# A change to a kernel

A Trainium2 kernel in raw Bass. Each change is traced through the code before it is run; then its result is given, and at the end why.

## The inputs

From the reference program:

~~~python
kernel_name = 'mk_perceiver_d2_seqx_r4_082b63'
~~~

The reference program's inputs, by name, type and shape:

~~~text
x: float32 [8, 64, 512]
ctx_2048: float32 [8, 1601, 512]
itok_BxS_0_1023: int32 [8, 64]
L0_xattn_W_kvc: float32 [512, 128]
L0_xattn_W_dq: float32 [512, 192]
L0_xattn_W_uq: float32 [192, 2048]
L0_xattn_W_qr: float32 [192, 1024]
L0_xattn_W_uk: float32 [128, 2048]
L0_xattn_W_kr: float32 [128, 64]
L0_xattn_W_uv: float32 [128, 2048]
L0_xattn_W_o: float32 [2048, 512]
L0_attn_Wq: float32 [512, 2048]
L0_attn_Wk: float32 [512, 2048]
L0_attn_Wv: float32 [512, 2048]
L0_attn_Wo: float32 [2048, 512]
L0_attn_lambda_init: float32 [16]
L0_ffn_w_gate_up: float32 [4096, 512]
L0_ffn_w_proj: float32 [512, 2048]
L1_xattn_decay: float32 []
L1_xattn_W_in: float32 [512, 512]
L1_xattn_b_in: float32 [512]
L1_xattn_W_out: float32 [512, 512]
L1_xattn_b_out: float32 [512]
L1_xattn_gamma: float32 [512]
L1_xattn_beta: float32 [512]
L1_attn_w_q: float32 [512, 512]
L1_attn_w_k: float32 [128, 512]
L1_attn_w_v: float32 [128, 512]
L1_attn_w_o: float32 [512, 512]
L1_attn_q_gain: float32 [16]
L1_ffn_SU_ug: float32 [512]
L1_ffn_SU_dp: float32 [2048]
L1_ffn_Wscale_ug: float32 [4096]
L1_ffn_Wscale_dp: float32 [512]
L1_ffn_W_up: float32 [2048, 512]
L1_ffn_W_gate: float32 [2048, 512]
L1_ffn_W_down: float32 [512, 2048]
~~~

## The kernel

This version passes the check below. Parts that the changes do not touch are left out, as marked.

~~~python
from contextlib import ExitStack
import numpy as np
import concourse.bass as bass
from concourse import mybir
F32 = mybir.dt.float32
F32R = mybir.dt.float32r
BF16 = mybir.dt.bfloat16
F16 = mybir.dt.float16
I32 = mybir.dt.int32
ALU = mybir.AluOpType
ACT = mybir.ActivationFunctionType
AX = mybir.AxisListType
P = 128
B, S, D = 8, 64, 512
N = B * S
M = N // P
C = D // P
# ... lines 18 to 21 left out
LAT, QC, ROPE = 128, 192, 64
H, HD = 16, 128
PAIRS = H // 2
# ... lines 25 to 30 left out
class Chain:
    def __init__(self, eng, sem):
        self.eng, self.sem, self.n, self.base = eng, sem, 0, 0
# ... lines 34 to 37 left out
    def wait(self, back=0):
        self.eng.wait_ge(self.sem, self.base + (self.n - back))
    def loop(self, start, end, body):
        with self.eng.Fori(start, end) as i:
# ... lines 42 to 72 left out
class Core:
    def __init__(self, nc, ctx, dram):
# ... lines 75 to 83 left out
        self.raw = [self.raw_all[:, k * 1024:(k + 1) * 1024] for k in range(4)]
        self.wh = [self.sb(f"w_high{k}", [P, 1024], F32R) for k in range(4)]
        self.wl = [self.sb(f"w_low{k}", [P, 1024], F32R) for k in range(4)]
# ... lines 87 to 89 left out
        self.bank = ctx.enter_context(nc.psum_tensor("banks", [P, 8, 512], F32))
        self.raw_full = [self.sem(f"raw_full{k}") for k in range(4)]
        self.split_hi = [self.sem(f"split_hi{k}") for k in range(4)]
        self.split_lo = [self.sem(f"split_lo{k}") for k in range(4)]
# ... lines 94 to 111 left out
    def fill(self, sp, k, n, pieces):
        if not (isinstance(n, int) and n == 1):
            sp.wait_ge(self.split_lo[k], n - 1)
        for dst, src in pieces:
            sp.dma_start(dst, src).then_inc(self.raw_full[k], 16 * (2 // len(pieces)))
    def split_high(self, act, k, n, cols=1024):
        act.wait_ge(self.raw_full[k], n * 32)
        self.nc.scalar.copy(self.wh[k][:, 0:cols], self.raw[k][:, 0:cols]).then_inc(self.split_hi[k], 1)
    def split_low(self, pool, k, n, cols=1024):
        pool.wait_ge(self.split_hi[k], n)
        self.nc.gpsimd.tensor_tensor(self.wl[k][:, 0:cols], self.raw[k][:, 0:cols],
                                     self.wh[k][:, 0:cols].bitcast(F32), ALU.subtract).then_inc(self.split_lo[k], 1)
class Normed:
    def __init__(self, core, scope, name, transposed=True, dt=F32R, xn=None):
        sb = lambda n, shape, dt: scope.enter_context(core.nc.sbuf_tensor(f"{name}_{n}", shape, dt))
        self.xn = sb("xn", [P, M, D], F32) if xn is None else xn
        if transposed:
            self.xTh, self.xTl = sb("xT_high", [P, C, N], dt), sb("xT_low", [P, C, N], dt)
            self.high = self.xTh[:, :, :].bitcast(F32) if dt == F32R else self.xTh[:, :, :]
class LayerNorm:
    def __init__(self, core, to, transposed=True, x=None, banks=2):
        self.to, self.x, self.banks = to, core.x if x is None else x, banks
        self.c, self.u, self.transposed = core, core.lns, transposed
        core.lns += 1
# ... lines 136 to 148 stand in the diff
            ch(nc.vector.bn_aggr(c.mv[:, m, :], c.stats[:, m, :]))
        ch.wait()
        nc.vector.tensor_scalar(c.std[:, 0, :], c.mv[:, :, 1], LN_EPS, None, ALU.add).then_inc(c.ln_var, 1)
        dve.wait_ge(c.ln_std, u + 1)
        ch(nc.vector.reciprocal(c.std[:, 2, :], c.std[:, 1, :]))
        ch.wait()
# ... lines 155 to 160 stand in the diff
                nc.vector.tensor_tensor(self.to.xTl[:, :, m * P:(m + 1) * P],
                                        c.bank[:, m % self.banks, :].rearrange("p (c t) -> p c t", c=C),
                                        self.to.high[:, :, m * P:(m + 1) * P],
                                        ALU.subtract).then_inc(c.ln_lo, 1)
# ... lines 165 to 190 left out
class ContextSums:
# ... lines 192 to 212 left out
    def place_rest(self, scope):
# ... lines 214 to 218 left out
        self.tail, self.part = self.c.raw[3][:, 0:D], self.c.raw[3][:, D:2 * D]
# ... lines 220 to 252 left out
    def vector_series(self, dve, ch):
        v, dec = self.c.nc.vector, self.dec
        dve.wait_ge(self.memsets, 3)
        dve.wait_ge(self.dec_e, 1)
        ch(v.tensor_reduce(self.sel[:, :], self.c.ident[:, :].rearrange("p (j i) -> p i j", j=4)[:, 0:2, :], AX.X, ALU.add))
        ch(v.tensor_scalar(dec[:, 2:3], dec[:, 1:2], 1.0, None, ALU.add))
        ch.wait()
        ch(v.reciprocal(dec[:, 3:4], dec[:, 2:3]))
        ch.wait()
        v.tensor_tensor_scan(self.geo[:, ::-1], dec[:, 3:4].broadcast_to([1, T]), self.ones8[:, 0:1].broadcast_to([1, T]), 0.0, ALU.mult, ALU.add).then_inc(self.geo_ok, 1)
    def vector_total(self, dve, ch):
        v = self.c.nc.vector
        dve.wait_ge(self.geo_ok, 1)
        ch(v.tensor_reduce(self.tot[:, 0, 0:1], self.geo, AX.X, ALU.add))
        ch.wait()
        v.tensor_scalar(self.tot[:, 1, :], self.tot[:, 0, 0:1].broadcast_to([1, B]), 1.0 / T, None, ALU.mult).then_inc(self.geo_ok, 1)
# ... lines 269 to 297 left out
class ContextSummary:
    def __init__(self, core, scope, sums):
        self.c, self.cs = core, sums
# ... lines 301 to 306 left out
    def place(self, scope):
        self.halves = [scope.enter_context(self.c.nc.sbuf_tensor("cy_summary_" + n, [B, D], F32R)) for n in ("high", "low")]
# ... lines 309 to 315 left out
        c, nc, cs = self.c, self.c.nc, self.cs
# ... lines 317 to 333 left out
    def vector(self, dve, f):
        v, cs = self.c.nc.vector, self.cs
        if f == 3:
            dve.wait_ge(self.s_done, 1)
            v.tensor_copy(self.stT[:, :, :], self.c.bank[:, 4, 0:C * B].rearrange("p (c b) -> p c b", c=C)).then_inc(cs.s_out, 1)
        if f == 5:
            v.tensor_copy(self.onehot[:, :], self.c.onehot[:, :]).then_inc(cs.s_out, 1)
        if f == 9:
            dve.wait_ge(self.s_done, 2)
            v.tensor_tensor(cs.summary[:, :], self.c.bank[0:B, 5, :], self.bias[1][:, :], ALU.add).then_inc(cs.s_out, 1)
        if f == 10:
            dve.wait_ge(cs.s_out, 3)
            v.tensor_copy(self.halves[0][:, :], cs.summary[:, :]).then_inc(cs.s_out, 1)
        if f == 11:
            dve.wait_ge(cs.s_out, 4)
            v.tensor_tensor(self.halves[1][:, :], cs.summary[:, :], self.halves[0][:, :].bitcast(F32), ALU.subtract).then_inc(cs.s_out, 1)
# ... lines 350 to 359 left out
    def vector(self, dve, ch, g, a, b):
        self.variance(ch, a, b)
        self.inverse(dve, ch, g, a, b)
# ... lines 363 to 380 left out
class SummaryAttention:
    def __init__(self, core, cs, cy, roots):
        self.c, self.cs, self.cy, self.roots = core, cs, cy, roots
# ... lines 384 to 405 left out
    def vector(self, dve, ch):
        c, v, rt, y = self.c, self.c.nc.vector, self.roots, self.y
        rt.vector(dve, ch, 0, 0, M)
        def first(m):
            dve.wait_ge(self.rows_done, m + 1)
            v.scalar_tensor_tensor(y[:, m, :], c.x[:, m, :], rt.inv(m), c.bank[:, m, :], ALU.mult, ALU.add).then_inc(self.y_ok, 1)
        def first_stats(m):
            dve.wait_ge(self.y_ok, m + 1)
            rt.stats(ch, m, y[:, m, :])
        first(0)
        for m in range(1, M):
            first(m)
            first_stats(m - 1)
        first_stats(M - 1)
        rt.vector(dve, ch, 1, 0, M)
        dve.wait_ge(self.in_, 32)
        def scaled(m):
            v.scalar_tensor_tensor(y[:, m, :], y[:, m, :], rt.mean(m), self.gb[:, 0, :], ALU.subtract, ALU.mult).then_inc(self.z_ok, 1)
        def added(m):
            dve.wait_ge(self.z_ok, m + 1)
            dve.wait_ge(self.x_beta, m + 1)
            v.scalar_tensor_tensor(c.x[:, m, :], y[:, m, :], rt.inv(m), c.x[:, m, :], ALU.mult, ALU.add).then_inc(self.x_ok, 1)
        def second_stats(m):
            dve.wait_ge(self.x_ok, m + 1)
            rt.stats(ch, m, c.x[:, m, :])
        for n in range(M + 2):
            if n < M:
                scaled(n)
            if 0 < n <= M:
                added(n - 1)
            if n > 1:
                second_stats(n - 2)
        rt.vector(dve, ch, 2, 0, M)
class WindowAttention:
    G, TG = N // 8, 8
    R4 = 4
    KEYS = WIN * 8
    UNITS = M * 3
# ... lines 444 to 449 left out
    def __init__(self, core, scope, ctxsum):
        self.c, self.cs = core, ctxsum
# ... lines 452 to 454 left out
        with ExitStack() as three:
            self.to = Normed(core, three, "wa")
            self.ln = LayerNorm(core, self.to, banks=4)
# ... lines 458 to 466 left out
        self.wkvc = small("wkvc", [P, C, LAT], F32)
# ... lines 468 to 472 left out
        self.seg8 = small("seg8", [8, self.G], I32)
        self.seg8f = small("seg8f", [8, 2, self.G], F32)
        self.rep = small("rep", [8, P], F32)
        self.g = small("g", [P, 6, self.G], F32)
        self.jrow = small("jrow", [P, WIN], F32)
        self.vb = small("vb", [P, self.G, WIN], F32)
# ... lines 479 to 483 left out
        with ExitStack() as one:
# ... lines 485 to 489 left out
            self.vt = a("vt", [P, self.G, WIN], F32)
# ... lines 491 to 517 left out
        self.in_, self.seg_f, self.idx_ok = sem("in_"), sem("seg_f"), sem("idx_ok")
# ... lines 519 to 522 left out
        self.qc_lo, self.g_done, self.cm_done, self.cm_out = sem("qc_lo"), sem("g_done"), sem("cm_done"), sem("cm_out")
        self.s_read = sem("s_read")
        self.qn_done, self.qn_hi, self.qn_lo, self.qr_done, self.qr_mul, self.qr_sum = (
            sem("qn_done"), sem("qn_hi"), sem("qn_lo"), sem("qr_done"), sem("qr_mul"), sem("qr_sum"))
# ... lines 527 to 532 left out
        self.y_done, self.y_add, self.cs_in, self.kst_out, self.qr_add = (
            sem("y_done"), sem("y_add"), sem("cs_in"), sem("kst_out"), sem("qr_add"))
        self.f = list(core.fills)
        for k, n in enumerate((1 + PAIRS + PAIRS // 2, PAIRS + PAIRS // 2, 1 + PAIRS + PAIRS // 2, PAIRS // 2)):
# ... lines 537 to 543 stand in the diff
        return (3, self.f[3] + 1 + i) if k == 0 else (1, self.f[1] + 1 + PAIRS + i)
    def output_rounds(self, eng, body):
        for k in range(2):
            body(0, k, k)
        with eng.Fori(1, PAIRS // 2 - 1) as i:
# ... lines 549 to 557 left out
    def sync(self, sp):
        c, d, nc = self.c, self.c.dram, self.c.nc
        f = self.f
        c.fill(sp, 2, f[2] + 1, [(c.raw[2][:, 0:C * 2 * P].rearrange("p (c n) -> p c n", c=C),
                                  d["L0_xattn_W_dq"].rearrange("(c p) n -> p c n", p=P))])
        kvc = d["L0_xattn_W_kvc"].rearrange("(c p) n -> p c n", p=P)
        c.fill(sp, 0, f[0] + 1, [(c.raw[0][:, 0:C * LAT].rearrange("p (c n) -> p c n", c=C), kvc)])
        with nc.allow_non_contiguous_dma(reason="512 ids"):
            sp.dma_start(self.seg8[:, :], d["itok"].rearrange("(g t) -> t g", t=8)).then_inc(self.in_, 16)
        for t, n in ((self.rep, "rep8"), (self.jrow, "jrow"), (self.wkr, "L0_xattn_W_kr")):
# ... lines 568 to 570 left out
        def load(i):
            c.fill(sp, 0, f[0] + 2 + i, [(c.raw[0][:, 0:3 * HD], d["L0_xattn_W_uq"][i, :, :])])
            src = d["L0_xattn_W_qr"][:, i * 2 * ROPE:(i + 1) * 2 * ROPE]
            c.fill(sp, 1, f[1] + 1 + i, [(c.raw[1][:, 0:2 * ROPE], src[0:P, :]), (c.raw[1][:, 2 * ROPE:4 * ROPE], src[QC - P:QC, :])])
            c.fill(sp, 2, f[2] + 2 + i, [(c.raw[2][:, 0:2 * LAT], d["L0_xattn_W_uk"][i, :, :])])
# ... lines 576 to 584 left out
        sp.wait_ge(self.kc_done, self.UNITS - 1)
# ... lines 586 to 596 left out
        def values(i, k):
            slot, n = self.slot_v(k, i)
            c.fill(sp, slot, n, [(c.raw[slot][:, 0:2 * HD], d["L0_xattn_W_uv"][:, bass.ds(i * 4 * HD + k * 2 * HD, 2 * HD)])])
        def outs(i, k):
            slot, n = self.slot_y(k, i)
            c.fill(sp, slot, n, [(c.raw[slot][:, :].rearrange("p (h n) -> p h n", h=2),
# ... lines 603 to 616 left out
    def gpsimd(self, pool, ch):
# ... lines 618 to 627 left out
        def rotate(m, a):
            kr, ro, tb = (t.rearrange("p j (a r) -> p j a r", a=2) for t in (self.kr_in[m % 2][:, :, :], self.kr[3][:, :, :], self.tab[:, M - 1 - m, :, :]))
            t1, t2 = self.kr[1][:, :, :], self.kr[2][:, :, :]
            if a == 0:
                pool.wait_ge(self.kr_out, 3 * m + 3)
            ch(nc.gpsimd.tensor_tensor(t1, kr[:, :, a, :], tb[:, :, 0, :], ALU.mult))
            ch(nc.gpsimd.tensor_tensor(t2, kr[:, :, 1 - a, :], tb[:, :, 1, :], ALU.mult))
            ch.wait()
            if m:
                pool.wait_ge(self.rt_done, 3 * m)
            nc.gpsimd.tensor_tensor(ro[:, :, a, :], t1, t2, ALU.add if a else ALU.subtract).then_inc(self.rot, 1)
            pool.wait_ge(self.rot, 2 * m + a + 1)
        def low(k, i):
            c.split_low(pool, k, f[k] + (k == 0) + 1 + i, (3 * HD, 4 * ROPE)[k])
# ... lines 642 to 646 left out
        for m in range(M):
            if m + 2 < M:
                gather(m + 2)
            if m == M - 1:
# ... lines 651 to 664 stand in the diff
            if i < PAIRS - 1:
                pool.wait_ge(self.qr_mul, 5 * i + 5)
                t1, t2 = self.t1[i % 2][:, :], self.t2[i % 2][:, :]
                nc.gpsimd.tensor_tensor(t1, t1, t2, ALU.add).then_inc(self.qr_add, 1)
        for k in range(2):
            c.split_low(pool, *self.slot_v(k, 0), 2 * HD)
        c.split_low(pool, *self.slot_y(0, 0))
        def outputs(i, k, n):
            if n < PAIRS - 2:
                c.split_low(pool, *self.slot_v(k, i + 1), 2 * HD)
            if n < PAIRS - 1:
                c.split_low(pool, *self.slot_y(1 - k, i + k))
        self.output_rounds(pool, outputs)
    def scalar_weights(self, act):
        self.c.split_high(act, 2, self.f[2] + 1, C * 2 * P)
        self.c.split_high(act, 0, self.f[0] + 1, C * LAT)
    def scalar(self, act):
        c, nc = self.c, self.c.nc
        f = self.f
        high = lambda k, i: c.split_high(act, k, f[k] + (k == 0) + 1 + i, (3 * HD, 4 * ROPE)[k])
# ... lines 685 to 697 left out
        def rope_out(u):
            m, j0 = u // 3, 3 * (u % 3)
            act.wait_ge(self.rt_done, u + 1)
            rows = slice(m // 2 * ROPE, m // 2 * ROPE + ROPE)
            for j in range(3):
                ins = nc.scalar.copy(self.krT[rows, m % 2, :, j0 + j, :], c.bank[0:ROPE, self.rope_bank(u), j * P:(j + 1) * P].rearrange("p (g t) -> p g t", t=8))
            ins.then_inc(self.rt_out, 1)
        for u in range(self.UNITS):
# ... lines 706 to 712 left out
            if u >= 6:
                rope_out(u - 6)
            if u:
                keys_out(u - 1)
            if u == 6:
# ... lines 718 to 729 stand in the diff
                for half in range(2):
                    nc.scalar.copy(self.qr[half * ROPE:(half + 1) * ROPE, :, i * 2 + h],
                                   self.t1[i % 2][h * ROPE:(h + 1) * ROPE, half * (N // 2):(half + 1) * (N // 2)]).then_inc(self.qr_sum, 1)
        for i in range(PAIRS):
            if i:
                act.wait_ge(self.qa_done, 2 * i)
                c.split_high(act, 2, f[2] + 2 + i, 2 * LAT)
# ... lines 737 to 750 stand in the diff
            nc.scalar.copy(self.qa[:, :, i * 2], c.bank[:, 4, :]).then_inc(self.qa_out, 1)
        act.wait_ge(self.qa_done, 2 * PAIRS)
        R = self.G // 4
# ... lines 754 to 810 left out
    def segments(self, dve, ch):
        v = self.c.nc.vector
        dve.wait_ge(self.in_, 16 * 6)
        ch(v.tensor_copy(self.seg8f[:, 0, :].rearrange("t (r a e) -> t r a e", a=2, e=2), self.seg8[:, :].rearrange("t (a r e) -> t r a e", a=2, e=2)))
        ch.wait()
        v.tensor_scalar(self.seg8f[:, 1, :], self.seg8f[:, 0, :], -float(2 * WIN), float(T + 2 * WIN), ALU.max, ALU.min).then_inc(self.seg_f, 1)
    def group_masks(self, dve, ch):
        v, g = self.c.nc.vector, self.g
        top = float(T - WIN)
        dve.wait_ge(self.g_done, 1)
        v.tensor_copy(g[:, 0, :], self.c.bank[:, 7, 0:self.G]).then_inc(self.g_out, 1)
        dve.wait_ge(self.g_out, 1)
        ch(v.tensor_scalar(g[:, 1, :], g[:, 0, :], -float(WIN - 1), top, ALU.add, ALU.min))
        ch.wait()
        ch(v.tensor_scalar(g[:, 2, :], g[:, 1, :], 0.0, None, ALU.max))
        ch.wait()
        ch(v.tensor_tensor(g[:, 3, :], g[:, 0, :], g[:, 2, :], ALU.subtract))
        ch.wait()
        ch(v.tensor_scalar(g[:, 4, :], g[:, 3, :], -float(WIN - 1), None, ALU.add))
        ch(v.tensor_scalar(g[:, 0, :], g[:, 3, :], 0.0, None, ALU.is_ge))
        ch.wait()
        ch(v.tensor_scalar(g[:, 1, :], g[:, 4, :], float(WIN - 1), None, ALU.is_le))
        ch.wait()
        ch(v.tensor_tensor(g[:, 5, :], g[:, 0, :], g[:, 1, :], ALU.mult))
    def key_masks(self, dve, ch):
        v, g = self.c.nc.vector, self.g
        wide = lambda a: a.unsqueeze(2).broadcast_to([P, self.G, WIN])
# ... lines 838 to 843 stand in the diff
        ch(v.tensor_scalar(self.vb[:, :, :], self.vt[:, :, :], -1.0, -NEG, ALU.add, ALU.mult))
    def empty_windows(self, dve, ch):
        v = self.c.nc.vector
        dve.wait_ge(self.cs_in, 16 * 4)
        ch(v.tensor_copy(self.segs[:, :], self.segb[:, :]))
        ch.wait()
# ... lines 850 to 864 stand in the diff
        def keys_low(u):
            for j in range(3):
                dve.wait_ge(self.t_hi, 3 * u + j + 1)
                v.tensor_tensor(self.cT[u % 2][1][:, :, j * P:(j + 1) * P], c.bank[:, self.TURN_BANKS[(3 * u + j) % 5], :].rearrange("p (c t) -> p c t", c=C),
                                self.cT[u % 2][0][:, :, j * P:(j + 1) * P].bitcast(F32), ALU.subtract).then_inc(self.t_lo, 1)
        keys_low(0)
        for u in range(self.UNITS):
            if u + 1 < self.UNITS:
                keys_low(u + 1)
            dve.wait_ge(self.kc_done, u + 1)
            if u:
# ... lines 876 to 888 stand in the diff
                dve.wait_ge(self.qn_hi, 2 * i + h + 1)
                v.tensor_tensor(self.qn[1][h][:, :], c.bank[:, h, :], self.qn[0][h][:, :].bitcast(F32), ALU.subtract).then_inc(self.qn_lo, 1)
        for i in range(PAIRS):
            if i < PAIRS - 1:
                queries_low(i)
            dve.wait_ge(self.qr_done, i + 1)
# ... lines 895 to 920 left out
        R = self.G // 4
# ... lines 922 to 924 left out
        for r in range(R + 2):
            if r < R:
# ... lines 927 to 939 left out
                v.tensor_tensor(s[:, :, :], s[:, :, :], mx[:, 0, :].unsqueeze(2).broadcast_to([P, 4, self.KEYS]), ALU.subtract).then_inc(self.s_sub, 1)
# ... lines 941 to 964 left out
        def low(i, k):
            for h in range(2):
                dve.wait_ge(self.oh_, 4 * i + 2 * k + h + 1)
                v.tensor_tensor(self.on[k][1][h][:, :], self.qa[:, :, i * 4 + k * 2 + h], self.on[k][0][h][:, :].bitcast(F32), ALU.subtract).then_inc(self.ol_, 1)
        low(0, 0)
        def outputs(i, k, n):
            if n < PAIRS - 1:
                low(i + k, 1 - k)
            for h in range(2):
                dve.wait_ge(self.v_hi, 4 * i + 2 * k + h + 1)
                v.tensor_tensor(self.vo[k][1][h][:, :], c.bank[:, 2 * k + h, :], self.vo[k][0][h][:, :].bitcast(F32), ALU.subtract).then_inc(self.v_lo, 1)
# ... lines 976 to 981 left out
    def tensor(self, pe):
        c, nc = self.c, self.c.nc
        f, K8 = self.f, self.KEYS
        self.ln.tensor(pe)
        pe.wait_ge(c.ln_lo, M * self.ln.t + M)
        pe.wait_ge(c.split_lo[2], f[2] + 1)
        for n in range(2):
            cols = lambda t: t[:, n * P:n * P + P]
            w = [t[:, 0:C * 2 * P].rearrange("p (c n) -> p c n", c=C) for t in (c.wh[2], c.wl[2])]
# ... lines 991 to 1007 left out
        def compress(u):
            pe.wait_ge(self.t_lo, 3 * u + 3)
            if u:
                pe.wait_ge(self.kst_out, u)
            w = [t[:, 0:C * LAT].rearrange("p (c n) -> p c n", c=C) for t in (c.wh[0], c.wl[0])]
            for j in range(C):
                ins = mm3(nc, c.bank[:, 0, 0:3 * P], (w[0][:, j, :], w[1][:, j, :]), tuple(t[:, j, :] for t in self.cT[u % 2]), j == 0, j == C - 1)
            ins.then_inc(self.kc_done, 1)
        def rope_keys(u):
            pe.wait_ge(self.kst_out, u + 1)
            if u:
                pe.wait_ge(self.kr_out, u)
            for j in range(3):
                ins = nc.tensor.matmul(c.bank[:, 1, j * ROPE:(j + 1) * ROPE], self.kst[:, j, :], self.wkr[:, :], start=True, stop=True)
            ins.then_inc(self.kr_done, 1)
# ... lines 1023 to 1035 stand in the diff
            if u + 1 < self.UNITS:
# ... lines 1037 to 1044 stand in the diff
                turn(u + 1, (2,))
# ... lines 1046 to 1053 stand in the diff
            if i:
                pe.wait_ge(self.qr_mul, 5 * i)
            w = c.wh[1], c.wl[1]
            mm3(nc, c.bank[:, 2, :], tuple(t[:, 0:2 * ROPE] for t in w), tuple(t[:, 0, :] for t in self.qc), True, False)
            mm3(nc, c.bank[:, 2, :], tuple(t[64:P, 2 * ROPE:4 * ROPE] for t in w), tuple(t[64:P, 1, :] for t in self.qc), False, True).then_inc(self.qr_done, 1)
        for i in range(PAIRS):
            if i == 0:
                pe.wait_ge(self.kst_out, self.UNITS)
                pe.wait_ge(self.kr_out, self.UNITS)
                pe.wait_ge(self.kc_out, self.UNITS)
            if i == PAIRS - 1:
                rope_queries(i)
            pe.wait_ge(c.split_lo[0], f[0] + 2 + i)
            w = c.wh[0], c.wl[0]
# ... lines 1068 to 1076 left out
            if i in (1, 2, 3):
                rope_turn(8 + i)
            if i == 0:
                pe.wait_ge(self.rt_out, 9)
            if i == 4:
                pe.wait_ge(self.rt_out, self.UNITS)
# ... lines 1083 to 1090 left out
            pe.wait_ge(c.split_lo[2], f[2] + 2 + i)
            for h in range(2):
# ... lines 1093 to 1095 left out
                cols = slice(h * LAT, (h + 1) * LAT)
                mm3(nc, c.bank[:, 4 + h, :], (c.wh[2][:, cols], c.wl[2][:, cols]), (self.qn[0][h][:, :], self.qn[1][h][:, :]), True, True).then_inc(self.qa_done, 1)
        self.cs.tensor_chunk(pe, 2, 0, 3)
        self.cs.tensor_chunk(pe, 2, 1, 3)
        R = self.G // 4
# ... lines 1101 to 1109 left out
        def sums(r):
            for b, k in self.ROUND_SUMS.get(r, ()):
# ... lines 1112 to 1116 left out
        for r in range(R + 2):
# ... lines 1118 to 1124 left out
            if r < R:
                if r:
                    pe.wait_ge(self.s_read, r)
                for e in range(2):
                    groups = [a * (self.G // 2) + 2 * r + e for a in range(2)]
# ... lines 1130 to 1135 left out
                    if e == 0:
                        sums(r)
# ... lines 1138 to 1140 left out
                for q in range(4):
                    g = q // 2 * (self.G // 2) + 2 * r + q % 2
# ... lines 1143 to 1163 left out
        def values(i, k, n):
            slot, fill = self.slot_v(k, i)
            pe.wait_ge(c.split_lo[slot], fill)
            for h in range(2):
# ... lines 1168 to 1171 left out
                mm3(nc, c.bank[:, 2 * k + h, :], (c.wh[slot][:, cols], c.wl[slot][:, cols]), tuple(part[h][:, :] for part in self.on[k]), True, True).then_inc(self.v_done, 1)
        def outputs(i, k, n):
# ... lines 1174 to 1176 left out
            pe.wait_ge(c.split_lo[slot], fill)
            pe.wait_ge(self.v_lo, 4 * i + 2 * k + 2)
            for m in range(M):
                for h in range(2):
                    ins = mm3(nc, c.bank[:, 4 + m, :], tuple(part[h][:, m * P:(m + 1) * P] for part in self.vo[k]),
                              tuple(t[:, h * D:(h + 1) * D] for t in (c.wh[slot], c.wl[slot])), n == 0 and h == 0, n == PAIRS - 1 and h == 1)
# ... lines 1183 to 1187 left out
class DiffAttention:
    def __init__(self, core, scope, ternary):
# ... lines 1190 to 1192 left out
        self.to = Normed(core, scope, "da")
        self.ln = LayerNorm(core, self.to, banks=4)
# ... lines 1195 to 1216 left out
    def load(self, sp, i, k):
        c, d = self.c, self.c.dram
        if k < 3:
            src = d[("L0_attn_Wq", "L0_attn_Wk", "L0_attn_Wv")[k]].rearrange("(c p) n -> p c n", p=P)[:, :, i * 2 * HD:(i + 1) * 2 * HD]
            c.fill(sp, k, self.f[k] + 1 + i, [(c.raw[k].rearrange("p (c n) -> p c n", c=C), src)])
        else:
            src = d["L0_attn_Wo"].rearrange("(h p) n -> p h n", p=P)[:, i * 2:i * 2 + 2, :]
            c.fill(sp, k, self.f[k] + 1 + i, [(c.raw[k].rearrange("p (h n) -> p h n", h=2), src)])
# ... lines 1225 to 1249 left out
    def gpsimd_first(self, pool):
        for k in self.FIRST:
            self.c.split_low(pool, k, self.f[k] + 1)
    def gpsimd(self, pool):
# ... lines 1254 to 1257 left out
        for k in (1, 3):
            self.c.split_low(pool, k, self.f[k] + 1)
    def scalar_first(self, act):
        for k in self.FIRST:
            self.c.split_high(act, k, self.f[k] + 1)
        self.ln.scalar_ready(act)
    def scalar(self, act):
        c, nc, tw = self.c, self.c.nc, self.tw
        self.ln.scalar_std(act)
        c.split_high(act, 1, self.f[1] + 1)
        self.ln.scalar_turned(act)
# ... lines 1269 to 1360 left out
    def vector(self, dve, ch, following):
# ... lines 1362 to 1371 left out
        def low(k, n):
            dve.wait_ge(c.split_hi[k], n)
            v.tensor_tensor(c.wl[k][:, :], c.raw[k][:, :], c.wh[k][:, :].bitcast(F32), ALU.subtract).then_inc(c.split_lo[k], 1)
        def out_low(i):
            for h in range(2):
                dve.wait_ge(self.o_hi, 2 * i + h + 1)
                v.tensor_tensor(self.ol[h][:, :], c.bank[:, 2 + h, :], self.oh[h][:, :].bitcast(F32), ALU.subtract).then_inc(self.o_lo, 1)
        def softmax(i):
# ... lines 1380 to 1384 left out
            for h in range(2):
# ... lines 1386 to 1390 left out
                v.tensor_tensor(s[:, :, :], s[:, :, :], mx[:, :].unsqueeze(2).broadcast_to([P, 8, S]), ALU.subtract).then_inc(self.s_sub, 1)
# ... lines 1392 to 1407 left out
        for i in range(PAIRS):
# ... lines 1409 to 1412 left out
            if not last:
                low(0, self.f[0] + 2 + i)
            tw.vector_quantise(dve, ch, 3 * i + 1)
            softmax(i)
            if not last:
                low(1, self.f[1] + 2 + i)
                low(2, self.f[2] + 2 + i)
            tw.vector_quantise(dve, ch, 3 * i + 2)
            if i:
                low(3, self.f[3] + 1 + i)
# ... lines 1423 to 1429 left out
    def tensor(self, pe):
        c, nc, tw = self.c, self.c.nc, self.tw
        w = lambda k: (c.wh[k][:, :].rearrange("p (c n) -> p c n", c=C), c.wl[k][:, :].rearrange("p (c n) -> p c n", c=C))
        def project(i):
            pe.wait_ge(self.o_lo, 2 * i + 2)
            pe.wait_ge(c.split_lo[3], self.f[3] + 1 + i)
            for m in range(M):
                for h in range(2):
                    o = tuple(t[h][:, m * P:(m + 1) * P] for t in (self.oh, self.ol))
                    ins = mm3(nc, c.bank[:, 4 + m, :], o, tuple(t[:, h * D:(h + 1) * D] for t in (c.wh[3], c.wl[3])),
                              i == 0 and h == 0, i == PAIRS - 1 and h == 1)
                ins.then_inc(self.y_done, 1)
        pe.wait_ge(c.ln_lo, M * self.ln.t + M)
        for i in range(PAIRS):
            for k in range(2):
                pe.wait_ge(c.split_lo[k], self.f[k] + 1 + i)
                for h in range(2):
# ... lines 1447 to 1450 left out
                    wh, wl = w(k)
                    for j in range(C):
                        cols = slice(h * HD, (h + 1) * HD)
                        ins = mm3(nc, c.bank[:, h, :], (wh[:, j, cols], wl[:, j, cols]), (self.to.xTh[:, j, :], self.to.xTl[:, j, :]), j == 0, j == C - 1)
# ... lines 1455 to 1468 left out
            pe.wait_ge(c.split_lo[2], self.f[2] + 1 + i)
            wh, wl = w(2)
# ... lines 1471 to 1509 left out
class Int8Weights:
# ... lines 1511 to 1513 left out
    MAGIC = 12582912.0
# ... lines 1515 to 1534 left out
    def vector(self, dve, ch):
        v, w, G = self.c.nc.vector, self.w, self.MAGIC
        dve.wait_ge(self.w_in, 16 * 4)
        int8_scales(v, ch, self.wsc, w[:, :, :])
        for t in range(self.WT):
            ch(v.tensor_scalar(w[:, t, :], w[:, t, :], self.wsc[:, 2, t:t + 1], G, ALU.mult, ALU.add))
        ch.wait()
        v.tensor_scalar(self.wq[:, :, :], w[:, :, :], G, None, ALU.subtract).then_inc(self.wq_ok, 1)
        for t in range(self.WT):
            v.tensor_scalar(self.diag[t], self.c.ident[:, :], self.wsc[:, 1, t:t + 1], None, ALU.mult).then_inc(self.diag_ok, 1)
# ... lines 1545 to 1577 left out
class TernaryWeights:
# ... lines 1579 to 1592 left out
        self.raw = [sb(f"raw{n}", [P, self.COLS], F32) for n in range(2)]
# ... lines 1594 to 1599 left out
    def load(self, sp, s):
# ... lines 1601 to 1603 left out
        sp.dma_start(self.raw[s % 2][:, :], src).then_inc(self.raw_in[s % 2], 16)
# ... lines 1605 to 1611 left out
    def scalar_cast(self, act, s):
# ... lines 1613 to 1615 left out
        self.c.nc.scalar.copy(self.w[s % self.DEEP][:, :], self.raw[s % 2][:, :]).then_inc(self.cast_ok, 1)
# ... lines 1617 to 1691 left out
class TernaryFFN:
# ... lines 1693 to 1701 left out
        self.to = Normed(core, scope, "ff", dt=F16, xn=xn)
        self.ln = LayerNorm(core, self.to, banks=4)
# ... lines 1704 to 1713 left out
        self.g_done, self.u_done, self.e_ok, self.h_ok, self.sq_ok, self.acc_ok = (
            core.sem("ff_g_done"), core.sem("ff_u_done"), core.sem("ff_e_ok"), core.sem("ff_h_ok"), core.sem("ff_sq_ok"), core.sem("ff_acc_ok"))
# ... lines 1716 to 1738 left out
    def scalar(self, act):
        c, nc = self.c, self.c.nc
        self.ln.scalar(act)
        def round_(i, first):
            for k in range(2):
                act.wait_ge(self.g_done, 2 * i + k + 1)
# ... lines 1745 to 1768 left out
    def vector(self, dve, ch, roots):
        c, nc, v = self.c, self.c.nc, self.c.nc.vector
        self.ln.vector_rest(dve, ch)
        def low(f):
            dve.wait_ge(self.hh_ok, f + 1)
            v.tensor_tensor(self.hl[f], self.e[f % 2][:, :], self.hh[:, f, :].bitcast(F32), ALU.subtract).then_inc(self.hl_ok, 1)
        for f in range(FT):
            dve.wait_ge(self.e_ok, f + 1)
            self.cy.vector(dve, f)
            dve.wait_ge(self.u_done, f + 1)
            v.tensor_tensor(self.e[f % 2][:, :], self.e[f % 2][:, :], c.bank[:, 2 * (f % 2) + 1, :], ALU.mult).then_inc(self.h_ok, 1)
            if f:
                low(f - 1)
        low(FT - 1)
        dve.wait_ge(self.ss_done, 1)
        v.tensor_scalar(self.inv[:, 0, :], c.bank[:, 0, 0:M], 1.0 / F0, BF16_EPS32, ALU.mult, ALU.add).then_inc(self.var, 1)
        dve.wait_ge(self.acc_ok, FT)
        self.iw.vector(dve, ch)
        dve.wait_ge(self.std, 1)
        ch(v.reciprocal(self.inv[:, 2, :], self.inv[:, 1, :]))
        ch.wait()
        dve.wait_ge(self.y_done, FT)
        for m in range(M + 1):
            if m < M:
                v.scalar_tensor_tensor(c.x[:, m, :], c.bank[:, 4 + m, :], self.inv[:, 2, m:m + 1], c.x[:, m, :], ALU.mult, ALU.add).then_inc(self.y_ok, 1)
            if m:
                dve.wait_ge(self.y_ok, m)
                roots.stats(ch, m - 1, c.x[:, m - 1, :])
    SUM_AT = 1
    ROWS_AT = {8: 0, 10: 1, 12: 2, 14: 3}
    def tensor(self, pe, summary):
# ... lines 1800 to 1828 left out
        pe.wait_ge(c.ln_lo, M * self.ln.t + 2)
        for n in range(2):
            product(0, n, early)
        pe.wait_ge(c.ln_lo, M * self.ln.t + M)
# ... lines 1833 to 1857 left out
class Int8Attention:
    NH, KVH, W = 16, 4, 32
    NB = NH + KVH
    QKV = Int8Weights.QKV
    EPS = float(np.finfo(np.float32).eps)
    def __init__(self, core, scope, weights, summary, roots, ffn, turner):
# ... lines 1864 to 1868 left out
        NH, W, NB = self.NH, self.W, self.NB
# ... lines 1870 to 2008 left out
    def vector(self, dve, ch):
        c, v, G, W, NH, NB = self.c, self.c.nc.vector, Int8Weights.MAGIC, self.W, self.NH, self.NB
        x, rt, ffn = self.sa.y, self.roots, self.ffn
        def normed(m):
            v.tensor_scalar(x[:, m, :], c.x[:, m, :], rt.mean(m), rt.inv(m), ALU.subtract, ALU.mult).then_inc(self.xn_ok, 1)
# ... lines 2014 to 2026 left out
        for n in range(M):
            v.tensor_scalar(x[:, n, :], x[:, n, :], self.asc[:, 2, n:n + 1], G, ALU.mult, ALU.add).then_inc(self.xr_ok, 1)
# ... lines 2029 to 2034 left out
        def sums(m):
# ... lines 2036 to 2051 left out
        def rotated(m):
# ... lines 2053 to 2060 left out
            v.tensor_tensor(self.rot[:, m, :, half:], self.ab[:, :, 0, half:], self.ab[:, :, 1, 0:half], ALU.subtract).then_inc(self.rot_ok, 1)
        def scores(m):
# ... lines 2063 to 2070 left out
            v.tensor_tensor(s, src, mx.unsqueeze(3).broadcast_to([P, 4, 4, S]), ALU.subtract).then_inc(self.s_sub, 1)
        def context(m):
# ... lines 2073 to 2084 left out
            v.tensor_scalar(y, y, ysc[:, 2, :], G, ALU.mult, ALU.add).then_inc(self.yr_ok, 1)
# ... lines 2086 to 2253 left out
class HadamardTables:
    def __init__(self, core, scope):
# ... lines 2256 to 2261 left out
        self.raw = [sb(f"raw{n}", [P, 2 * D]) for n in range(HadamardFFN.RING)]
# ... lines 2263 to 2277 left out
class HadamardFFN:
    AHEAD = 2
    RING = 3
    def __init__(self, core, down, tables, roots):
        self.c, self.dw, self.tab, self.roots = core, down, tables, roots
        self.raw = [t[:, :] for t in tables.raw]
        self.xh = tables.xh
        self.h_w, self.l_w = core.wh[0:2], core.wl[0:2]
        self.xp = [[t[:, :].rearrange("p (c t) -> p c t", c=C) for t in half[2:4]] for half in (core.wh, core.wl)]
# ... lines 2287 to 2294 left out
        self.g_done, self.u_done, self.e_ok, self.h_ok, self.hh_ok, self.hl_ok = (
            sem("g_done"), sem("u_done"), sem("e_ok"), sem("h_ok"), sem("hh_ok"), sem("hl_ok"))
# ... lines 2297 to 2308 left out
    def load(self, sp, t):
        if t >= self.RING:
            self.wait_low(sp, t - self.RING)
        sp.dma_start(self.raw[t % self.RING], self.c.dram["L1_ffn_W_up"][t, :, :]).then_inc(self.raw_in[t % self.RING], 16)
    def wait_low(self, eng, t):
        if t < self.AHEAD:
            eng.wait_ge(self.w_lo_first, t + 1)
        else:
            eng.wait_ge(self.w_lo, t - self.AHEAD + 1)
# ... lines 2318 to 2323 left out
    def gpsimd_first(self, pool):
        for t in range(self.AHEAD):
            pool.wait_ge(self.w_hi, t + 1)
            self.c.nc.gpsimd.tensor_tensor(self.l_w[t][:, :], self.raw[t], self.h_w[t][:, :].bitcast(F32), ALU.subtract).then_inc(self.w_lo_first, 1)
# ... lines 2328 to 2330 left out
    def mixed(self, eng, e, m, step, done):
        x, t = (b.rearrange("p (a b n) -> p a b n", a=2, b=2) for b in (self.xn[m], self.xm[m % 2]))
        for k, op in enumerate((ALU.add, ALU.subtract)):
            e.tensor_tensor(t[:, :, k, :], x[:, :, 0, :], x[:, :, 1, :], op).then_inc(step, 1)
        eng.wait_ge(step, 2 * (m % 2) + 2)
        for k, op in enumerate((ALU.add, ALU.subtract)):
            e.tensor_tensor(x[:, k, :, :], t[:, 0, :, :], t[:, 1, :, :], op).then_inc(done, 1)
    def gpsimd(self, pool):
        g, c = self.c.nc.gpsimd, self.c
        for t in range(FT):
# ... lines 2341 to 2343 left out
            g.tensor_tensor(self.hp[1][t % 2][:, :], self.h[t % 2][:, :], self.hp[0][t % 2][:, :].bitcast(F32), ALU.subtract).then_inc(self.hl_ok, 1)
# ... lines 2345 to 2347 left out
    def high(self, act, t):
        act.wait_ge(self.raw_in[t % self.RING], 16 * (t // self.RING + 1))
        if t >= 2:
            act.wait_ge(self.u_done, t - 1)
        self.c.nc.scalar.copy(self.h_w[t % 2][:, :], self.raw[t % self.RING]).then_inc(self.w_hi, 1)
# ... lines 2353 to 2367 left out
    def scalar(self, act):
# ... lines 2369 to 2380 left out
        for t in range(FT):
            act.wait_ge(self.g_done, t + 1)
# ... lines 2383 to 2391 left out
            if t + 2 < FT:
                self.high(act, t + 2)
            act.wait_ge(self.h_ok, t + 1)
            nc.scalar.copy(self.hp[0][t % 2][:, :], self.h[t % 2][:, :]).then_inc(self.hh_ok, 1)
    def low(self, dve, t):
        dve.wait_ge(self.w_hi, t + 1)
        self.c.nc.vector.tensor_tensor(self.l_w[t % 2][:, :], self.raw[t % self.RING], self.h_w[t % 2][:, :].bitcast(F32), ALU.subtract).then_inc(self.w_lo, 1)
    def down_low(self, dve, t):
        dve.wait_ge(self.hw_hi, t + 1)
        self.c.nc.vector.tensor_tensor(self.hw[1][t % 2][:, :], self.dw.tile(t), self.hw[0][t % 2][:, :].bitcast(F32), ALU.subtract).then_inc(self.hw_lo, 1)
    def vector_normed(self, dve, ms):
        v, rt = self.c.nc.vector, self.roots
        for m in ms:
            v.tensor_scalar(self.xn[m], self.c.x[:, m, :], rt.mean(m), rt.inv(m), ALU.subtract, ALU.mult).then_inc(self.n_ok, 1)
# ... lines 2406 to 2408 left out
    def vector_turned(self, dve, m):
        dve.wait_ge(self.x_hi, m + 1)
        at = m % 2 * P
        self.c.nc.vector.tensor_tensor(self.xp[1][m // 2][:, :, at:at + P], self.c.bank[:, m, :].rearrange("p (c t) -> p c t", c=C),
                                       self.xp[0][m // 2][:, :, at:at + P].bitcast(F32), ALU.subtract).then_inc(self.x_lo, 1)
    def vector_transformed(self, dve, p):
        for n in range(2):
            dve.wait_ge(self.xh_hi, 2 * p + n + 1)
            part = lambda t: t[:, 2 * n:2 * n + 2, p * 2 * P:(p + 1) * 2 * P]
            self.c.nc.vector.tensor_tensor(part(self.xh[1]), self.c.bank[:, 2 * p + n, :].rearrange("p (c t) -> p c t", c=2),
                                           part(self.xh[0]).bitcast(F32), ALU.subtract).then_inc(self.xh_lo, 1)
    def vector(self, dve, ch):
        c, v = self.c, self.c.nc.vector
        self.roots.variance(ch, 2, 4)
        self.vector_turned(dve, 0)
        self.roots.inverse(dve, ch, 4, 2, 4)
        self.vector_normed(dve, (2, 3))
        self.vector_turned(dve, 1)
        for m in (2, 3):
            dve.wait_ge(self.su_ok, m + 1)
            self.mixed(dve, v, m, self.mix_ok, self.x_mixed)
        self.vector_transformed(dve, 0)
        for m in (2, 3):
            self.vector_turned(dve, m)
        self.vector_transformed(dve, 1)
        dve.wait_ge(self.sc_done, 1)
        rd = 1.0 / float(np.sqrt(np.float32(D)))
        s = c.bank[:, 7, 0:3 * FT].rearrange("p (n f) -> p n f", n=3)
        v.tensor_copy(self.sc[:, 2, :], s[:, 2, :]).then_inc(self.sc_ok, 1)
        v.tensor_scalar(self.sc[:, 1, :], s[:, 1, :], rd, None, ALU.mult).then_inc(self.sc_ok, 1)
        dve.wait_ge(self.sc_ok, 2)
        v.scalar_tensor_tensor(self.sc[:, 0, :], s[:, 0, :], rd, self.sc[:, 2, :], ALU.mult, ALU.mult).then_inc(self.sc_ok, 1)
        self.down_low(dve, 0)
        for t in range(FT):
            if t + 1 < FT:
                self.down_low(dve, t + 1)
            dve.wait_ge(self.dh_hi, t + 1)
            v.tensor_tensor(self.dh[1][t % 2][:, :], c.bank[:, 3, :], self.dh[0][t % 2][:, :].bitcast(F32), ALU.subtract).then_inc(self.dh_lo, 1)
            dve.wait_ge(self.e_ok, t + 1)
            dve.wait_ge(self.u_done, t + 1)
            if t >= 2:
                dve.wait_ge(self.hl_ok, t - 1)
            v.scalar_tensor_tensor(self.h[t % 2][:, :], c.bank[:, (2 * t + 1) % 3, :], self.sc[:, 0, t:t + 1], self.e[:, :], ALU.mult, ALU.mult).then_inc(self.h_ok, 1)
            if t + 2 < FT:
                self.low(dve, t + 2)
        def scaled(m):
            dve.wait_ge(self.y_done, FT + m)
            v.tensor_tensor(self.t[:, m, :], c.bank[:, 4 + m, :], self.tab.out_scale[:, :], ALU.mult).then_inc(self.t_ok, 1)
        def added(m):
            dve.wait_ge(self.t_ok, m + 1)
            v.tensor_tensor(c.x[:, m, :], c.x[:, m, :], self.t[:, m, :], ALU.add).then_inc(self.y_ok, 1)
        for m in range(3):
            scaled(m)
        added(2)
        scaled(3)
        added(3)
# ... lines 2465 to 2483 left out
    def tensor(self, pe):
# ... lines 2485 to 2519 left out
        product(0, 1, second).then_inc(self.g_done, 1)
        product(0, 0, second).then_inc(self.u_done, 1)
        for t in range(FT):
            if t:
# ... lines 2524 to 2526 left out
                product(t, 1, slice(0, N)).then_inc(self.g_done, 1)
# ... lines 2528 to 2533 left out
def build(nc, dram, out):
    with ExitStack() as ctx:
        core = Core(nc, ctx, dram)
        ready = core.sem("out_stored")
        sums = ContextSums(core)
        with ExitStack() as keep:
            with ExitStack() as sems:
                core.recycle_scope, core.recycled = sems, []
                with ExitStack() as scope:
                    window = WindowAttention(core, scope, sums)
# ... lines 2544 to 2547 left out
            with ExitStack() as scope:
                ffn0 = TernaryFFN(core, scope, ternary, sums)
# ... lines 2550 to 2552 left out
        summary = SummaryAttention(core, sums, ffn0.cy, roots)
# ... lines 2554 to 2563 left out
        after_window = lambda eng: eng.wait_ge(window.y_add, M)
        after_diff = lambda eng: eng.wait_ge(diff.y_add, M)
        after_ffn0 = lambda eng: eng.wait_ge(ffn0.y_ok, M)
        after_cleared = lambda eng: eng.wait_ge(cleared, 1)
        with nc.Block() as block:
            @block.sync
            def _(sp):
                sums.sync_decay(sp)
                window.sync_ids(sp)
# ... lines 2573 to 2575 left out
                window.sync(sp)
# ... lines 2577 to 2603 left out
            def _(pool):
                ch = Chain(pool, core.pool_step)
                window.gpsimd(pool, ch)
# ... lines 2607 to 2623 left out
            def _(act):
                sums.scalar(act)
                act.wait_ge(core.const_in, 16 * 3)
                nc.scalar.copy(core.identb[:, :], core.ident[:, :]).then_inc(core.identb_ok, 1)
                window.ln.scalar_std(act)
                window.scalar_weights(act)
                window.ln.scalar_turned(act)
                window.scalar(act)
# ... lines 2632 to 2634 left out
                ffn0.ln.scalar_ready(act)
# ... lines 2636 to 2648 left out
                heads.scalar(act)
                ffn1.scalar(act)
            @block.vector
            def _(dve):
# ... lines 2653 to 2660 stand in the diff
                diff.vector(dve, ch, ffn0.ln)
                after_diff(dve)
                ffn0.vector(dve, ch, roots)
# ... lines 2664 to 2668 left out
            def _(pe):
                pe.wait_ge(core.const_in, 16 * 3)
                pe.wait_ge(core.identb_ok, 1)
                window.tensor(pe)
                after_window(pe)
                diff.ln.tensor(pe)
# ... lines 2675 to 2684 left out
def kernel(**inputs):
# ... lines 2686 to 2698 left out
    data["L0_xattn_W_uk"] = np.ascontiguousarray(data["L0_xattn_W_uk"].reshape(LAT, PAIRS, 2, HD).transpose(1, 3, 2, 0).reshape(PAIRS, HD, 2 * LAT))
# ... lines 2700 to 2718 left out
~~~

## The check

Each version is built for the chip and then run in the instruction-level simulator with its race detector on. The run must end, and the outputs must be finite and agree with the reference within bounds. A version can fail by a data race, a semaphore race, a deadlock, NaN or inf, wrong values, a read of memory that it has not written, or a refusal by the build. The simulator fills memory that was never written with NaN and refuses most reads of bytes that still belong to an earlier tile.

## Change 1, to the kernel above

~~~diff
--- before.py
+++ after.py
@@ -136,13 +136,13 @@
         self.t = core.lnts
         if transposed:
             core.lnts = self.t + 1
-    def vector(self, dve, ch):
+    def vector(self, dve, ch, ahead=None):
         for m in range(M):
             self.vector_stats(ch, m)
-        self.vector_rest(dve, ch)
+        self.vector_rest(dve, ch, ahead)
     def vector_stats(self, ch, m):
         ch(self.c.nc.vector.bn_stats(self.c.stats[:, m, :], self.x[:, m, :]))
-    def vector_rest(self, dve, ch):
+    def vector_rest(self, dve, ch, ahead=None):
         c, nc, u = self.c, self.c.nc, self.u
         ch.wait()
         for m in range(M):
@@ -155,6 +155,8 @@
         for m in range(M):
             nc.vector.tensor_scalar(self.to.xn[:, m, :], self.x[:, m, :], c.mv[:, m, 0:1], c.std[:, 2, m:m + 1],
                                     ALU.subtract, ALU.mult).then_inc(c.ln_xn, 1)
+        if ahead:
+            ahead(dve)
         if self.transposed:
             for m in range(M):
                 dve.wait_ge(c.ln_hi, M * self.t + m + 1)
@@ -537,7 +539,7 @@
             core.fills[k] += n
     @staticmethod
     def rope_bank(u):
-        return 6 if u == 8 else 7
+        return {7: 6, 8: 5}.get(u, 7)
     def slot_v(self, k, i):
         return (0, self.f[0] + 2 + PAIRS + i) if k == 0 else (2, self.f[2] + 2 + PAIRS + i)
     def slot_y(self, k, i):
@@ -651,14 +653,15 @@
                 low(1, 0)
                 c.split_low(pool, 2, f[2] + 2, 2 * LAT)
                 low(0, 0)
-            rotate(m, 0)
-            if m == M - 1:
-                low(0, 1)
-                low(1, 1)
-            rotate(m, 1)
+            for a in range(2):
+                rotate(m, a)
+        low(0, 1)
+        low(1, 1)
+        c.split_low(pool, 2, f[2] + 3, 2 * LAT)
         for i in range(PAIRS):
             if i:
-                c.split_low(pool, 2, f[2] + 2 + i, 2 * LAT)
+                if i > 1:
+                    c.split_low(pool, 2, f[2] + 2 + i, 2 * LAT)
                 if i < PAIRS - 1:
                     low(0, i + 1)
                     low(1, i + 1)
@@ -718,12 +721,11 @@
                 high(1, 0)
             if u == 8:
                 c.split_high(act, 2, f[2] + 2, 2 * LAT)
-        rope_out(6)
         act.wait_ge(self.kc_done, self.UNITS)
         high(0, 0)
         keys_out(self.UNITS - 1)
-        rope_out(7)
-        rope_out(8)
+        for u in (6, 7, 8):
+            rope_out(u)
         def rotated(i):
             act.wait_ge(self.qr_add, i + 1)
             for h in range(2):
@@ -737,14 +739,14 @@
             for h in range(2):
                 act.wait_ge(self.qn_done, 2 * i + h + 1)
                 nc.scalar.copy(self.qn[0][h][:, :], c.bank[:, h, :]).then_inc(self.qn_hi, 1)
+            if i < PAIRS - 1:
+                act.wait_ge(self.qr_done, i + 1)
+                high(0, i + 1)
+                high(1, i + 1)
             if i:
                 rotated(i - 1)
             if i in (1, 2, 3):
                 rope_out(8 + i)
-            if i < PAIRS - 1:
-                act.wait_ge(self.qr_done, i + 1)
-                high(0, i + 1)
-                high(1, i + 1)
             if i in (3, 6):
                 self.cs.scalar_sum(act, i // 3 - 1, 6)
             act.wait_ge(self.qa_done, 2 * i + 1)
@@ -838,6 +840,8 @@
         j = self.jrow[:, :].unsqueeze(1).broadcast_to([P, self.G, WIN])
         ch(v.tensor_tensor(self.vb[:, :, :], j, wide(g[:, 4, :]), ALU.is_ge))
         ch(v.tensor_tensor(self.vt[:, :, :], j, wide(g[:, 3, :]), ALU.is_le))
+    def key_offsets(self, dve, ch):
+        v = self.c.nc.vector
         ch.wait()
         ch(v.tensor_tensor(self.vt[:, :, :], self.vb[:, :, :], self.vt[:, :, :], ALU.mult))
         ch.wait()
@@ -850,15 +854,14 @@
         ch(v.tensor_scalar(self.inv[:, :], self.segs[:, :], 0.0, None, ALU.is_lt))
         ch.wait()
         ch(v.scalar_tensor_tensor(self.inv[:, :], self.segs[:, :], float(T + WIN - 2), self.inv[:, :], ALU.is_gt, ALU.add))
+    def weights_low(self, dve, k, w):
+        c, f = self.c, self.f
+        dve.wait_ge(c.split_hi[k], f[k] + 1)
+        c.nc.vector.tensor_tensor(c.wl[k][:, 0:w], c.raw[k][:, 0:w], c.wh[k][:, 0:w].bitcast(F32), ALU.subtract).then_inc(c.split_lo[k], 1)
     def vector(self, dve, ch, following):
         c, nc, v = self.c, self.c.nc, self.c.nc.vector
         f = self.f
-        for k, w in ((2, C * 2 * P), (0, C * LAT)):
-            dve.wait_ge(c.split_hi[k], f[k] + 1)
-            v.tensor_tensor(c.wl[k][:, 0:w], c.raw[k][:, 0:w], c.wh[k][:, 0:w].bitcast(F32), ALU.subtract).then_inc(c.split_lo[k], 1)
-        self.segments(dve, ch)
-        self.cs.vector_series(dve, ch)
-        self.cs.vector_total(dve, ch)
+        self.weights_low(dve, 0, C * LAT)
         for n in range(2):
             dve.wait_ge(self.qc_hi, n + 1)
             v.tensor_tensor(self.qc[1][:, n, :], c.bank[:, 2 + n, :], self.qc[0][:, n, :].bitcast(F32), ALU.subtract).then_inc(self.qc_lo, 1)
@@ -876,13 +879,19 @@
                 dve.wait_ge(self.kr_done, u)
                 dve.wait_ge(self.kc_out, u)
             v.tensor_copy(self.kst[:, :, :], c.bank[:, 0, 0:3 * P].rearrange("p (j t) -> p j t", j=3)).then_inc(self.kst_out, 1)
+            if u == 0:
+                self.segments(dve, ch)
             if u == 1:
+                self.cs.vector_total(dve, ch)
+            if u == 2:
+                self.group_masks(dve, ch)
+            if u == 3:
+                ch.wait()
                 self.cs.vector_columns(dve)
-                self.group_masks(dve, ch)
-            if u == 2:
-                ch.wait()
                 self.key_masks(dve, ch)
-            if u == 3:
+            if u == 4:
+                self.key_offsets(dve, ch)
+            if u == 5:
                 self.empty_windows(dve, ch)
         def queries_low(i):
             for h in range(2):
@@ -1023,13 +1032,11 @@
         def rope_turn(u):
             m, j0 = u // 3, 3 * (u % 3)
             pe.wait_ge(self.rot, 2 * m + 2)
-            if u and u != 8:
+            if u and u not in (7, 8):
                 pe.wait_ge(self.rt_out, u)
             for j in range(3):
                 ins = nc.tensor.transpose(c.bank[0:ROPE, self.rope_bank(u), j * P:(j + 1) * P], self.kr[3][:, j0 + j, :], c.ident[:, :])
             ins.then_inc(self.rt_done, 1)
-        pe.wait_ge(self.seg_f, 1)
-        nc.tensor.matmul(c.bank[:, 7, 0:self.G], self.rep[:, :], self.seg8f[:, 1, :], start=True, stop=True).then_inc(self.g_done, 1)
         turn(0, (0, 1, 2))
         pe.wait_ge(c.split_lo[0], f[0] + 1)
         for u in range(self.UNITS):
@@ -1037,8 +1044,6 @@
                 turn(u + 1, (0, 1))
             if u == 5:
                 pe.wait_ge(self.cs.col_ok, 2)
-            if u == self.UNITS - 1:
-                rope_turn(u - 5)
             if u:
                 rope_keys(u - 1)
             if u + 1 < self.UNITS:
@@ -1046,8 +1051,11 @@
                 if u >= 5:
                     rope_turn(u - 5)
             compress(u)
-        rope_turn(7)
-        rope_turn(8)
+            if u == 1:
+                pe.wait_ge(self.seg_f, 1)
+                nc.tensor.matmul(c.bank[:, 7, 0:self.G], self.rep[:, :], self.seg8f[:, 1, :], start=True, stop=True).then_inc(self.g_done, 1)
+        for u in (6, 7, 8):
+            rope_turn(u)
         rope_keys(self.UNITS - 1)
         def rope_queries(i):
             pe.wait_ge(c.split_lo[1], f[1] + 1 + i)
@@ -2653,8 +2661,9 @@
                 ch = Chain(dve, core.dve_step)
                 dve.wait_ge(core.const_in, 16 * 3)
                 window.ids(dve, ch)
+                sums.vector_series(dve, ch)
                 dve.wait_ge(core.x_in, 32)
-                window.ln.vector(dve, ch)
+                window.ln.vector(dve, ch, lambda eng: window.weights_low(eng, 2, C * 2 * P))
                 window.vector(dve, ch, diff.ln)
                 after_window(dve)
                 diff.ln.vector_rest(dve, ch)
~~~

### Trace

1. The diff, in order.
 - LayerNorm: an optional `ahead(dve)` call between the `ln_xn` loop and the `ln_lo` loop.
 - `rope_bank`: u=7 moves to bank 6, u=8 to bank 5, the rest stay on 7.
 - gpsimd: both rotates of m=3 run first, then `low(0,1)`, `low(1,1)` and slot 2 fill f[2]+3; the loop skips slot 2 at i=1.
 - scalar: `keys_out(11)` comes before `rope_out(6,7,8)`; `high(0,i+1)` and `high(1,i+1)` come before `rotated(i-1)`.
 - vector: `key_masks` is cut in two; `weights_low` is added; `segments` goes to u=0, `vector_total` to u=1, `group_masks` to u=2, columns and key masks to u=3, offsets to u=4, `empty_windows` to u=5.
 - tensor: `rope_turn(6..8)` all follow the unit loop; the `seg_f` wait and the `g_done` matmul move from before `turn(0)` to after `compress(1)`.
 - build: `vector_series` runs before the LayerNorm, and `weights_low(2)` inside it.

2. LayerNorm and `ahead`. DVE waits `split_hi[2]` at f[2]+1. ACT runs `scalar_std`, then `scalar_weights`, which waits only `raw_full[2]` and `raw_full[0]`, then `scalar_turned`. ACT therefore needs nothing from DVE's later `ln_lo` work to reach that split. The other callers pass no `ahead`, so None skips the call. PE waits `split_lo[2]` at f[2]+1 before the qc matmuls, and `split_lo[0]` before `compress(0)`. No cycle.

3. Rope banks. Could rope_turn(7) or (8) overwrite turn data in banks 6 and 5? Both follow `compress(11)`, which executes `pe.wait_ge(self.t_lo, 3 * u + 3)` = 36. Each t_lo subtraction first waits its t_hi, so all 36 turns have been read by ACT and DVE. The next printed writer of bank 5 is the qa matmul `c.bank[:, 4 + h, :]` at i=0, h=1, and `if i == 0: pe.wait_ge(self.rt_out, 9)` stands before it. rope_out(8) supplies the ninth increment. Closed.

4. The order around the unit loop's end. PE: rope_turn(6) waits rt_out 6, from rope_out(5) in ACT's u=11 trip; rope_turn(7) and (8) have no rt_out wait; rope_keys(11) follows. ACT: kc_done 12, `high(0,0)`, `keys_out(11)`, then rope_out(6..8). keys_out(11) needs PE past rope_turn(8), which needs only rot 6 and rt_out 6. rot 6 comes from m=2, where pool needs kr_out 9 and rt_done 6, both supplied inside the loop. No cycle is seen.

5. Pool's early slot 2 split. Fill f[2]+3 needs split_hi f[2]+3, which ACT issues at i=1 after `qa_done` 2. Only then does pool add pair 0 and give qr_add 1. ACT needs qr_add 1 at `rotated(0)`, later in its i=1 trip. Between them ACT waits qn_done 4 and qr_done 2; rope_queries(1) needs split_lo[1] f[1]+2, which pool's `low(1,1)` gives earlier. For a middle trip, i=3: ACT issues high(0,4) before `rotated(2)`, which waits qr_add 3 from pool's i=2 trip; that trip's lows need highs from ACT's i=2 trip. The last trip, i=7, loads no next slot. wl[2] of pair 0 is free because qa_done 2 precedes the split. Closed on the printed lines.

6. Key masks. `key_offsets` begins with `ch.wait()`, which covers the vb and vt writes of u=3. It uses only `v`, vb and vt, so the missing `j` and `wide` do no harm.

7. Bank 7 and `g_done`. Could rope_turn(0) overwrite the group sums before DVE copies them? DVE copies at u=2 and waits `g_out` 1. PE reaches rope_turn(0) at u=5 after rope_keys(4) waited kst_out 5, which DVE gives at u=4, later in its order. Liveness: seg_f comes from DVE's u=0 trip after kst_out 1, and PE needs it only after compress(1). Closed.

8. `vector_series` and `vector_total`. The series now needs only memsets 3, dec_e 1, ident and its own chain. The total at u=1 needs geo_ok 1. The consumers of `geo_ok` 2 and the place of geo in SBUF are left out, so neither a cycle nor an overlap can be judged.

9. The removed PE wait. The old `pe.wait_ge(self.seg_f, 1)` stood before `turn(0)`. seg_f is produced by `segments`, whose first line is `dve.wait_ge(self.in_, 16 * 6)`. In `sync`, the loop over `((self.rep, "rep8"), (self.jrow, "jrow"), (self.wkr, "L0_xattn_W_kr"))` follows the `in_` DMA of seg8; its body is left out, but it loads constants of the same set. The old wait thus told PE that rep and wkr had landed.

10. Which PE reads of those tiles now precede it? rep is read only by the moved matmul, directly after the wait. wkr is read by `nc.tensor.matmul(c.bank[:, 1, ...], self.kst[:, j, :], self.wkr[:, :], ...)` in rope_keys. First trips on PE: u=0 is turn(1) and compress(0). u=1 is turn(2,(0,1)), then `if u: rope_keys(u - 1)`, that is rope_keys(0), then turn(2,(2,)), compress(1), and only then `pe.wait_ge(self.seg_f, 1)`. The first three wkr matmuls run before the wait.

11. Does rope_keys(0) get the order another way? It waits `kst_out` 1 only, since u=0 skips `kr_out`. DVE gives kst_out 1 at the copy of u=0 and calls `segments` after it, so DVE has not waited `in_` at that increment. Before the change DVE ran `segments` ahead of the unit loop, so even kst_out carried the order; both paths are gone. `split_lo[0]` f[0]+1 follows raw_full[0], a separate DMA issued before the wkr one. By the Trainium skill's DMA page, DMAs of one issuing engine do not complete in FIFO order and only the full semaphore count shows that data landed, so that fill says nothing about wkr. t_lo and t_hi follow gathers and transposes, which do not name wkr.

12. Could an unseen line restore it? A wait on `in_` in the omitted parts before u=1 would, on PE itself or on another engine ahead of an increment that PE has waited for by then, directly or through a chain. None is printed, and the printed code relied on `seg_f`. From u=2 on, rope_keys is safe because the PE wait has passed.

13. Weighing. Step 8 apart, the bank, slot and wait-cycle checks show no fault on printed lines. The unclosed one is wkr: its DMA write and rope_keys(0)'s PE read are unordered on every schedule, whichever lands first in time. Early loading probably keeps the values right, but a race detector goes by order. The forecast is a data race on `wkr` at the first rope_keys; the remaining doubt is the left-out lines.

Verdict before the run: it fails with a data race (chance of passing: 27 in 100).

### Result

The version failed with a data race.

~~~text
RaceCondition: Single-core race (core 0)
READ(wa_wkr) without proper synchronization with prior op WRITE(wa_wkr) that updates wa_in_ to 64, but this READ only waited on wa_in_ >= 0. The prior op is SDMA packets on HWDGE queue of SP (qSPDynamicHW) engines 0,1,2,3,4,5,6,7,8,9,10,11,12,13,14,15 (#11 on engine 0).
Prior Instruction I-63 :  SP DMACopy out=[dt.float32@wa_wkr_set:[[64, 128], [1, 64]]] in=[dt.float32@in_L0_xattn_W_kr_set:[[64, 128], [1, 64]]] queue=qSPDynamicHW mode=Copy oob_is_err=True cce_op=AluOpType.bypass single_packet=False ant_dge_precooked=True  update:S[wa_in_]+=16
Current Instruction I-4754 :  PE Matmult wait:S[wa_kst_out]>=1 out=[dt.float32@banks_set+512:[[4096, 128], [1, 64]]] in=[dt.float32@wa_wkr_set:[[64, 128], [1, 64]], dt.float32@wa_kst_set:[[384, 128], [1, 128]]] start_tensor_calc=True stop_tensor_calc=True tile_size=(128, 128) tile_position=(0, 0) 
~~~

## Trying a fix

Steps 10 and 11 found it: I-4754 is the first matmul of `rope_keys(0)`, holding only `wa_kst_out` >= 1, while I-63's write of `wa_wkr` brings `wa_in_` to 64. The repair moves the `seg_f` wait ahead of that call; `segments` still waits all 16 * 6.

~~~diff
--- before.py
+++ after.py
@@ -1046,4 +1046,6 @@
                 pe.wait_ge(self.cs.col_ok, 2)
             if u:
+                if u == 1:
+                    pe.wait_ge(self.seg_f, 1)
                 rope_keys(u - 1)
             if u + 1 < self.UNITS:
@@ -1053,5 +1055,4 @@
             compress(u)
             if u == 1:
-                pe.wait_ge(self.seg_f, 1)
                 nc.tensor.matmul(c.bank[:, 7, 0:self.G], self.rep[:, :], self.seg8f[:, 1, :], start=True, stop=True).then_inc(self.g_done, 1)
         for u in (6, 7, 8):
~~~

DVE gives `seg_f` after waiting `in_` at 96, so every wkr read on PE now follows its load, and the later matmul into bank 7 stays covered. No cycle arises: DVE's u=0 trip needs the turns of units 0 and 1 and `compress(0)`, all issued before the moved wait. The remaining risk is a second fault hidden by the first, likely around `geo_ok` or the columns, whose consumers are left out. Passing is the likelier outcome. Chance of passing: 83 in 100.

The patched version passed the check.

The run confirms that waiting `seg_f` before `rope_keys(0)` orders the read; the patched version was not run on a chip. The patch cures the fault. It orders more than the fault asks: `rope_keys(0)` now also stands behind the arithmetic of `segments`, though of what that wait adds it needs only the arrival of `wkr`, and `compress(1)`, whose printed operands include none of the loads counted on `in_`, stands behind it too. That 96 on `in_` stands for all its loads, `wkr` among them, rests on lines left out; the passing run agrees with it. Calling `segments` before the first `kst_out` increment would be another place to mend (not run). The feared second fault did not show.

## Why change 1 failed

Before the change at least two paths protected this read: PE waited `seg_f` before `turn(0)`, and DVE ran `segments` before its first `kst_out`.

The deciding rule is the Trainium skill's on DMA: only the full semaphore count shows that data has landed, and no wait for that count was ordered before `rope_keys(0)` any more. The fill behind `split_lo[0]` was issued before the `wkr` load, so it could not show that this load had landed, in whatever order the two complete. A chip could therefore read stale `wkr` and get wrong keys. The load is issued early, so it would likely land in time (not run).

The trace in hindsight. Steps 9 to 11 decided it, and they hold.

Step 9 rested on a loop body left out; the message confirms that the `wkr` DMA raises `wa_in_`. Step 12 left open an unseen wait on `in_`; the message shows that none ordered this read. Step 8 left `geo_ok` and the place of `geo` open. The patched version keeps those lines and passes, so no cycle or overlap shows there in the simulator. The same pass finds no fault with the bank, mask and slot moves of steps 3 to 7.

To carry over. When a wait is moved later on an engine's queue, list everything that the wait ordered, including the DMA loads that its producer had itself waited for, and check each access that the move lets run first, along with any second path through the producer's program order.
